# Earlier start of the routed-expert phase: split region padding, first unit fixed to expert 0, unit-order table computed later

A Trainium2 kernel in raw Bass, reviewed for correctness before it was run.

## The reference

~~~python
import numpy as np
import jax
import jax.numpy as jnp
def _softmax(x, axis=-1):
    return jax.nn.softmax(x, axis=axis)
def _gelu(x):
    return jax.nn.gelu(x, approximate=True)
def _silu(x):
    return jax.nn.silu(x)
def _sigmoid(x):
    return jax.nn.sigmoid(x)
def _layernorm(x, axis=-1, eps=1e-05):
    m = jnp.mean(x, axis=axis, keepdims=True)
    v = jnp.var(x, axis=axis, keepdims=True)
    return (x - m) / jnp.sqrt(v + eps)
def _scatter_add(tgt, idx, src, axis=0):
    return tgt.at[idx].add(src)
def _segment_sum(src, seg, n):
    return jax.ops.segment_sum(src, seg, n)
kernel_name = 'mk_gnn_ffn_d1_gnn_r32_8581ef'
def setup_inputs(seed: int=0):
    np.random.seed(seed)
    _w = jnp.asarray
    def _rec_inputs():
        import jax
        import jax.numpy as jnp
        _gk = jax.random.key(seed)
        x = -0.0003713 + 1 * jax.random.normal(jax.random.fold_in(_gk, 1), (3125, 256), jnp.float32)
        src = jax.random.randint(jax.random.fold_in(_gk, 2), (50000,), 0, 3125, jnp.int32)
        dst = jax.random.randint(jax.random.fold_in(_gk, 3), (50000,), 0, 3125, jnp.int32)
        _o = jnp.argsort(dst, stable=True)
        src = src[_o]
        dst = dst[_o]
        return (x, src, dst)
    x, src, dst = _rec_inputs()
    def _L0_gnn_setup():
        import jax, jax.numpy as jnp
        import numpy as np
        N = 50000
        E = 12500
        D_IN = 256
        D_HID = 256
        D_OUT = 256
        def _sage_conv(x, edge_index, W_l, W_r, b):
            src, dst = (edge_index[0], edge_index[1])
            msgs = x[src]
            agg_sum = jax.ops.segment_sum(msgs, dst, num_segments=x.shape[0])
            deg = jax.ops.segment_sum(jnp.ones((edge_index.shape[1],), x.dtype), dst, num_segments=x.shape[0])
            agg = agg_sum / jnp.maximum(deg, 1.0)[:, None]
            return agg @ W_l + x @ W_r + b
        key = jax.random.key(seed)
        ks = jax.random.split(key, 8)
        x = jax.random.normal(ks[0], (N, D_IN), dtype=jnp.float32)
        edge_index = jax.random.randint(ks[1], (2, E), 0, N, dtype=jnp.int64)
        def glorot(k, fan_in, fan_out):
            lim = float(np.sqrt(6.0 / (fan_in + fan_out)))
            return jax.random.uniform(k, (fan_in, fan_out), jnp.float32, -lim, lim)
        return {'x': x, 'edge_index': edge_index, 'W1_l': glorot(ks[2], D_IN, D_HID), 'W1_r': glorot(ks[3], D_IN, D_HID), 'b1': jnp.zeros((D_HID,), jnp.float32), 'W2_l': glorot(ks[4], D_HID, D_OUT), 'W2_r': glorot(ks[5], D_HID, D_OUT), 'b2': jnp.zeros((D_OUT,), jnp.float32)}
    _L0_gnn_all = _L0_gnn_setup()
    _L0_gnn_in = {k: v for k, v in _L0_gnn_all.items() if k in ('W1_l', 'W1_r', 'b1', 'W2_l', 'W2_r', 'b2')}
    del _L0_gnn_all
    def _L0_ffn_setup():
        import jax, jax.numpy as jnp
        import numpy as np
        NUM_EXPERTS = 8
        TOP_K = 2
        B, S, D = (8, 256, 256)
        def _moe(tokens, router_w, w1, b1, w2, b2):
            N = tokens.shape[0]
            E = router_w.shape[0]
            logits = tokens.astype(jnp.float32) @ router_w.astype(jnp.float32).T
            probs = jax.nn.softmax(logits, axis=-1)
            rw, re = jax.lax.top_k(probs, TOP_K)
            if TOP_K > 1:
                rw = rw / jnp.maximum(rw.sum(-1, keepdims=True), 1e-12)
            rw = rw.astype(tokens.dtype)
            combine = jnp.zeros((N, E), tokens.dtype).at[jnp.arange(N)[:, None], re].set(rw)
            out = tokens
            for e in range(E):
                h = jax.nn.gelu(tokens @ w1[e] + b1[e], approximate=False)
                y = h @ w2[e] + b2[e]
                out = out + combine[:, e:e + 1] * y
            return out
        key = jax.random.key(seed)
        ks = jax.random.split(key, 4)
        scale = 1.0 / np.sqrt(D).astype(np.float32)
        return {'input_embeddings': jax.random.normal(ks[0], (B, S, D), jnp.float32), 'router_w': jax.random.normal(ks[1], (NUM_EXPERTS, D), jnp.float32) * scale, 'w1': jax.random.normal(ks[2], (NUM_EXPERTS, D, D), jnp.float32) * scale, 'b1': jnp.zeros((NUM_EXPERTS, D), jnp.float32), 'w2': jax.random.normal(ks[3], (NUM_EXPERTS, D, D), jnp.float32) * scale, 'b2': jnp.zeros((NUM_EXPERTS, D), jnp.float32)}
    _L0_ffn_all = _L0_ffn_setup()
    _L0_ffn_in = {k: v for k, v in _L0_ffn_all.items() if k in ('router_w', 'w1', 'b1', 'w2', 'b2')}
    del _L0_ffn_all
    return {'x': x, 'src': src, 'dst': dst, 'L0_gnn_W1_l': _L0_gnn_in['W1_l'], 'L0_gnn_W1_r': _L0_gnn_in['W1_r'], 'L0_gnn_b1': _L0_gnn_in['b1'], 'L0_gnn_W2_l': _L0_gnn_in['W2_l'], 'L0_gnn_W2_r': _L0_gnn_in['W2_r'], 'L0_gnn_b2': _L0_gnn_in['b2'], 'L0_ffn_router_w': _L0_ffn_in['router_w'], 'L0_ffn_w1': _L0_ffn_in['w1'], 'L0_ffn_b1': _L0_ffn_in['b1'], 'L0_ffn_w2': _L0_ffn_in['w2'], 'L0_ffn_b2': _L0_ffn_in['b2']}
def reference(x, src, dst, L0_gnn_W1_l, L0_gnn_W1_r, L0_gnn_b1, L0_gnn_W2_l, L0_gnn_W2_r, L0_gnn_b2, L0_ffn_router_w, L0_ffn_w1, L0_ffn_b1, L0_ffn_w2, L0_ffn_b2):
    import jax
    import jax.numpy as jnp
    def _L0_gnn_ref(x, edge_index, W1_l, W1_r, b1, W2_l, W2_r, b2):
        import jax, jax.numpy as jnp
        import numpy as np
        N = 50000
        E = 12500
        D_IN = 256
        D_HID = 256
        D_OUT = 256
        def _sage_conv(x, edge_index, W_l, W_r, b):
            src, dst = (edge_index[0], edge_index[1])
            msgs = x[src]
            agg_sum = jax.ops.segment_sum(msgs, dst, num_segments=x.shape[0])
            deg = jax.ops.segment_sum(jnp.ones((edge_index.shape[1],), x.dtype), dst, num_segments=x.shape[0])
            agg = agg_sum / jnp.maximum(deg, 1.0)[:, None]
            return agg @ W_l + x @ W_r + b
        h = _sage_conv(x, edge_index, W1_l, W1_r, b1)
        h = jax.nn.relu(h)
        out = _sage_conv(h, edge_index, W2_l, W2_r, b2)
        return out
    def _L0_ffn_ref(input_embeddings, router_w, w1, b1, w2, b2):
        import jax, jax.numpy as jnp
        import numpy as np
        NUM_EXPERTS = 8
        TOP_K = 2
        B, S, D = (8, 256, 256)
        def _moe(tokens, router_w, w1, b1, w2, b2):
            N = tokens.shape[0]
            E = router_w.shape[0]
            logits = tokens.astype(jnp.float32) @ router_w.astype(jnp.float32).T
            probs = jax.nn.softmax(logits, axis=-1)
            rw, re = jax.lax.top_k(probs, TOP_K)
            if TOP_K > 1:
                rw = rw / jnp.maximum(rw.sum(-1, keepdims=True), 1e-12)
            rw = rw.astype(tokens.dtype)
            combine = jnp.zeros((N, E), tokens.dtype).at[jnp.arange(N)[:, None], re].set(rw)
            out = tokens
            for e in range(E):
                h = jax.nn.gelu(tokens @ w1[e] + b1[e], approximate=False)
                y = h @ w2[e] + b2[e]
                out = out + combine[:, e:e + 1] * y
            return out
        b, s, d = input_embeddings.shape
        tokens = input_embeddings.reshape(b * s, d)
        return _moe(tokens, router_w, w1, b1, w2, b2).reshape(b, s, d)
    edge_index = jnp.stack([src, dst])
    x = x + _L0_gnn_ref(_layernorm(x, axis=-1), edge_index, L0_gnn_W1_l, L0_gnn_W1_r, L0_gnn_b1, L0_gnn_W2_l, L0_gnn_W2_r, L0_gnn_b2)
    x = x + _L0_ffn_ref(_layernorm(x, axis=-1)[None], L0_ffn_router_w, L0_ffn_w1, L0_ffn_b1, L0_ffn_w2, L0_ffn_b2)[0]
    return x
_drawn_inputs = setup_inputs
def setup_inputs(seed=0):
    import zlib
    import numpy as np
    out = dict(_drawn_inputs(seed))
    spreads = {'L0_gnn_b1': (0.0, 0.1),
     'L0_gnn_b2': (0.0, 0.1),
     'L0_ffn_b1': (0.0, 0.378),
     'L0_ffn_b2': (0.0, 0.1)}
    factors = {}
    for name, (base, spread) in spreads.items():
        noise = np.random.default_rng([zlib.crc32(name.encode()), seed]).standard_normal(out[name].shape)
        drawn = base * np.exp(spread * noise) if base else spread * noise
        out[name] = jnp.asarray(drawn.astype(out[name].dtype))
    for name, factor in factors.items():
        out[name] = (out[name] * factor).astype(out[name].dtype)
    return out
~~~

## The kernel before

This version passed the check below.

Parts that the change does not touch are left out, as marked.

~~~python
from contextlib import ExitStack
import concourse.bass as bass
from concourse import mybir
F32 = mybir.dt.float32
F16 = mybir.dt.float16
I32 = mybir.dt.int32
U32 = mybir.dt.uint32
ALU = mybir.AluOpType
ACT = mybir.ActivationFunctionType
AX = mybir.AxisListType
RMAX = bass.bass_isa.ReduceOp.max
P = 128
EPS = 1e-5
EXPONENT_AT = 23
def build(nc, x, src, dst, w1l, w1r, b1, w2l, w2r, b2, router_w, ew1, eb1, ew2, eb2, out):
    N, D = x.shape
    E = src.shape[0]
    KD = D // P
    NT = -(-N // P)
    LAST = N - (NT - 1) * P
    WD = 5
    KEYS = NT * WD
    GW = 8
    HALF = 2
    OF_BANK = 4
    NW = NT * P // WD
    NGROUP = NW // GW
    WPP = P
    NG = NW // WPP
    PARTS = ((0, 3), (3, NG))
    NEED = [-(-(t + 1) * P // (GW * WD)) for t in range(NT)]
    LEAD = 2
    FIRST_GROUPS = NEED[LEAD - 1]
    X_PARTS = ((0, 2), (2, 6), (6, 12), (12, 18), (18, NT - 1), (NT - 1, NT))
    LN_PARTS = ((0, 2), (2, 6), (6, 12), (12, 18), (18, NT))
    DEG_AT = 400
    RUN = 125
    FIRSTS = 4
    CHUNK = FIRSTS * RUN
    NCH = E // CHUNK
    ALL_COLS = 400
    ALL_ROWS = E // ALL_COLS
    AC = NT * P + GW * WD
    SPARE_AT = NT * P
    NE = router_w.shape[0]
    TOPK = 2
    BATCH = 4
    FIRST_OF = (0, 4, 8, 12, 16, 20, 23)
    NB = len(FIRST_OF)
    IN_BATCH = [b - a for a, b in zip(FIRST_OF, FIRST_OF[1:] + (NT,))]
    KEPT = 2 * BATCH
    LAST_AT = (NB - 1) * BATCH + IN_BATCH[-1] - 1
    SUMS = 4
    PAIR = 2 * P
    REGION = N + PAIR + (-(N + PAIR)) % 16
    MAX_PAIRS = (TOPK * N) // PAIR + NE
    UNITS = 4
    MIN_ROUNDS = -(-TOPK * N // (PAIR * UNITS))
    MAX_ROUNDS = -(-MAX_PAIRS // UNITS)
    NTAB = UNITS * MAX_ROUNDS + 4
    MID_BATCH = 3
    XW = D + 8
    COEF, CHOSEN, NODE_ID = D, D + TOPK, D + 2 * TOPK
# ... lines 64 to 66 left out
    with ExitStack() as ctx:
        def sb(name, shape, dt):
            return ctx.enter_context(nc.sbuf_tensor(name, shape, dt))
        def sem(name):
            return ctx.enter_context(nc.semaphore(name))
        bank = [ctx.enter_context(nc.psum_tensor(f"bank{i}", [P, 512], F32)) for i in range(4, 8)]
        counts_ps = ctx.enter_context(nc.psum_tensor("counts_ps", [P, 4, 512], F32))
        z1_dram = nc.dram_tensor("z1_dram", (NT * P, D), F32, kind="Internal").ap()
        z2_dram = nc.dram_tensor("z2_dram", (NT * P, D), F32, kind="Internal").ap()
        y2_dram = nc.dram_tensor("y2_dram", (NT * P, 2 * D), F16, kind="Internal").ap()
        xs_dram = nc.dram_tensor("xs_dram", (NE * REGION + PAIR + TOPK * P, XW), F32, kind="Internal").ap()
# ... lines 78 to 112 left out
        STEP = 4
        STEPS = ALL_COLS // STEP
# ... lines 115 to 219 left out
        FREE_TILES = 2 * KD * D // P
        ew2_sb, eb2_sb = (adj[:, n * NE:(n + 1) * NE, 0:2 * KD * D].bitcast(F32) for n in range(2))
        ew1_sb = adj[:, 2 * NE:3 * NE, 0:2 * KD * D].bitcast(F32)
        assert 3 * NE <= NT and KD == 2
        def ew(of, e, k):
            return of[:, bass.ds(e, 1), k * D:(k + 1) * D].rearrange("p a n -> p (a n)")
        moe_used = [2 * KD * D]
# ... lines 227 to 256 left out
        bound = expert([2 * NE], F32)
        weight = expert([2 * NE], F32)
        skip = expert([NE], F32)
        past = expert([2 * NE, NTAB], F32)
        landed = expert([2 * NE, NTAB], F32)
        skipped = expert([NE, NTAB], F32)
        tab_e = expert([NTAB], F32)
        tab_w = expert([NTAB], F32)
        tab_row = expert([NTAB], F32)
        tab_ef = expert([NTAB], F32)
        tab_ei = expert([NTAB], I32)
        tab_wi = expert([NTAB], I32)
        tab_ri = expert([NTAB], I32)
        nround_i = expert([2], I32)
        names = ["edges_in", "x_in", "w_in", "consts", "iota", "first_ge", "firsts", "chunk_ix", "start_ix",
                 "keys", "keys_tr", "onehot", "counted", "adj_in", "wsq", "wnorm", "wsum", "wroot", "scaled",
                 "var_in", "rstd_in", "normed", "nrm_tr", "nrm_t_in", "projected", "hi_in", "yz_in",
                 "agg", "z_in", "h_in", "y2_out", "zx_taken", "sums_free", "logits_in", "tok_free", "pad_ok",
                 "flag_in", "flag_all", "tri_in", "rw_in", "u_ready", "u_out", "logits", "top", "expd",
                 "masks", "prefix", "slots", "flag_out", "all_in", "all_free", "all_keys", "all_onehot",
                 "all_counted", "y_free", "z2_last", "all_window", "all_kept", "all_done", "deg_eq", "deg_counted", "all_degrees",
                 "held", "pool_held", "pool_step", "z1_in", "table", "ends", "padded", "zeros", "meta_in",
                 "ew_in", "b1_in", "xe_tr", "xe_t_in", "hid", "ge_in", "ye_ps", "ye_in",
                 "ysum_in", "rdeg_in", "w1_in"]
        S = {n: sem(n) for n in names}
        for n in ("next_in", "wl_in", "wr_in", "w2_in", "b_in", "var1_in", "rstd1_in", "rel_in"):
            S[n] = sem(n)
        x1_in = [sem(f"x1_in{c}") for c in range(len(X_PARTS))]
        z_out = [sem(f"z_out{q}") for q in range(2)]
        DIRECT = 2
        CHUNKS = ((0, 5), (5, 10), (10, 15), (15, 20), (20, NT - DIRECT))
        NQ = len(CHUNKS)
        y2_in = [sem(f"y2_in{c}") for c in range(NQ)]
        chain = sem("dve_chain")
        chunk_in = [sem(f"chunk_in{q}") for q in range(2)]
        run_in = [sem(f"run_in{q}") for q in range(2)]
        scattered = [sem(f"scattered{q}") for q in range(2)]
        xe_in = [sem(f"xe_in{s}") for s in range(2)]
        ye_out = [sem(f"ye_out{u}") for u in range(UNITS)]
# ... lines 296 to 307 left out
        lo_at = (counts_ps[0:RUN, 1, 0:sizes[0]], counts_ps[0:RUN, 3, sizes[1]:2 * sizes[1]])
        rel_at = (counts_ps[0:RUN, 2, 0:sizes[0]], counts_ps[0:RUN, 2, 0:sizes[1]])
        def tile_rows(ap, t):
            return ap[bass.ds(t * P, P), :]
        def all_z1(engine):
            for q in range(2):
                engine.wait_ge(z_out[q], 16 * len(range(q, NT, 2)))
        def groups_of(t):
            return range(NEED[t + LEAD - 1], NEED[t + LEAD]) if t + LEAD < NT else range(0)
        def pad_experts(engine, of):
            engine.wait_ge(S["ends"], 1)
            engine.wait_ge(S["zeros"], 1)
            for e in of:
                end = engine.value_load(end_i[0:1, e:e + 1], min_val=e * REGION, max_val=e * REGION + N)
                engine.dma_start(xs_dram[bass.ds(end, PAIR), :].rearrange("(h p) n -> p h n", p=P),
                                 pad_t.rearrange("p (h n) -> p h n", h=1).to_broadcast((P, 2, XW))
                                 ).then_inc(S["padded"], 16)
        @block.sync
        def _(sp):
            def x_part(c):
                lo, hi = X_PARTS[c]
                sp.dma_start(yx[:, lo:hi, :], x[lo * P:hi * P, :].rearrange("(t p) n -> p t n", p=P)
                             ).then_inc(x1_in[c], 16)
            def weights(to, of, done):
                sp.dma_start(to, of.rearrange("(k p) n -> p k n", p=P)).then_inc(S[done], 16)
            x_part(0)
            sp.dma_start(dchunk, chunks).then_inc(S["edges_in"], 16)
# ... lines 335 to 339 left out
            for b, v in ((b1b, b1), (b2b, b2)):
                sp.dma_start(b[:, :], v.rearrange("(a n) -> a n", a=1).to_broadcast((P, D))).then_inc(S["b_in"], 16)
            for c in range(2, len(X_PARTS) - 1):
                x_part(c)
            sp.wait_ge(S["pad_ok"], 1)
# ... lines 345 to 387 left out
            with sp.Fori(0, NE) as e:
                node_tile(e + FREE_TILES)
                sp.wait_ge(S["agg"], NT + FREE_TILES)
                sp.dma_start(ew2_sb[:, bass.ds(e, 1), :].rearrange("p a (k n) -> p (a k) n", n=D),
                             ew2[bass.ds(e, 1), :, :].rearrange("a (k p) n -> p (a k) n", p=P)
                             ).then_inc(S["ew_in"], 16)
                sp.dma_start(ew1_sb[:, bass.ds(e, 1), :].rearrange("p a (k n) -> p (a k) n", n=D),
                             ew1[bass.ds(e, 1), :, :].rearrange("a (k p) n -> p (a k) n", p=P)
                             ).then_inc(S["ew_in"], 16)
                sp.dma_start(ew(eb2_sb, e, 0), eb2[bass.ds(e, 1), :].to_broadcast((P, D))).then_inc(S["ew_in"], 16)
            with sp.Fori(FREE_TILES + NE, NT - 2) as t:
                node_tile(t)
            sp.wait_ge(S["zx_taken"], NT - 1)
            sp.dma_start(zi[:, :], z2_dram[(NT - 1) * P:, :]).then_inc(S["z_in"], 16)
            sp.dma_start(xt[0:LAST, :], x[(NT - 1) * P:N, :]).then_inc(S["x_in"], 16)
            sp.wait_ge(S["u_ready"], NT - 1)
            sp.dma_start(out[(NT - 2) * P:(NT - 1) * P, :], uo).then_inc(S["u_out"], 16)
            sp.wait_ge(S["u_ready"], NT)
            sp.dma_start(out[(NT - 1) * P:, :], uo[0:LAST, :]).then_inc(S["u_out"], 16)
            pad_experts(sp, range(0, NE // 2))
            for u in range(UNITS):
                sp.wait_ge(ye_out[u], 32)
            sp.wait_ge(S["table"], 1)
            def row_of(i):
                return sp.value_load(tab_ri[0:1, bass.ds(i, 1)], min_val=0, max_val=NE * REGION)
            def load_rows(row, s):
                sp.dma_start(xe[s], xs_dram[bass.ds(row, PAIR), :].rearrange("(h p) n -> p h n", p=P)
                             ).then_inc(xe_in[s], 16)
            first_row = row_of(0)
            sp.wait_ge(S["padded"], 16 * NE)
            for q in range(2):
                sp.wait_ge(scattered[q], 16 * TOPK * len(range(q, NT, 2)))
            load_rows(first_row, 0)
            load_rows(row_of(1), 1)
            third_row = row_of(2)
            sp.wait_ge(S["xe_tr"], 1)
            sp.wait_ge(S["meta_in"], 1)
            load_rows(third_row, 0)
            rounds = sp.value_load(nround_i[0:1, 0:1], min_val=MIN_ROUNDS, max_val=MAX_ROUNDS)
            with sp.Fori(0, rounds) as n:
                for u in range(UNITS):
                    i, s = n * UNITS + u, u % 2
                    row = row_of(i + 3)
                    sp.wait_ge(S["xe_tr"], n * UNITS + (u + 2))
                    sp.sem_inc(S["held"], 1)
                    sp.wait_ge(S["meta_in"], n * UNITS + (u + 2))
                    sp.sem_inc(S["held"], 1)
                    load_rows(row, 1 - s)
            for u in range(UNITS):
                sp.wait_ge(ye_out[u], rounds * 32 + 32)
                sp.sem_inc(S["held"], 1)
        @block.gpsimd
        def _(pool):
# ... lines 441 to 443 left out
            g.iota(iota_4[:, :, :], [[1, P], [0, HALF]], base=1, channel_multiplier=0,
                   allow_small_or_imprecise_dtypes=True).then_inc(S["iota"], 1)
            pool.wait_ge(S["consts"], 1)
            g.affine_select(out=ident[:, :], in_=ident[:, :], compare_op=ALU.not_equal, fill=1.0, base=0,
                            pattern=[[-1, P]], channel_multiplier=1).then_inc(S["iota"], 1)
            def root_of(c):
                at = slice(*LN_PARTS[c])
                pool.wait_ge(S["var1_in"], c + 1)
                g.tensor_tensor(ln_scale[:, at], veps[:, at], minus_half[:, at], ALU.pow).then_inc(S["pool_step"], 1)
                pool.wait_ge(S["pool_step"], c + 1)
                g.tensor_tensor(ln_bias[:, at], ln_scale[:, at], nmean[:, at], ALU.mult).then_inc(S["rstd1_in"], 1)
            def run_gathers(part):
                pool.wait_ge(S["start_ix"], part + 1)
                for k in range(*PARTS[part]):
                    for r, v in ((run_d, runs_dst), (run_s, runs_src)):
# ... lines 459 to 462 left out
            root_of(1)
            pool.wait_ge(S["chunk_ix"], 1)
            for part, (lo, hi) in enumerate(PARTS):
                for k in range(lo, hi):
# ... lines 467 to 473 left out
            root_of(4)
            pool.wait_ge(S["flag_in"], len(PARTS))
            g.partition_all_reduce(flag_all[:, :], flag[:, :], P, RMAX).then_inc(S["flag_all"], 1)
            pool.wait_ge(S["counted"], NGROUP)
            g.iota(iota_ei, [[1, NE]], base=0, channel_multiplier=0).then_inc(S["iota"], 1)
            g.iota(iota_j, [[1, NTAB]], base=0, channel_multiplier=0).then_inc(S["iota"], 1)
            pool.wait_ge(S["tri_in"], 1)
            g.affine_select(out=node[:, LAST_AT:LAST_AT + 1], in_=node[:, LAST_AT:LAST_AT + 1], compare_op=ALU.is_ge, fill=0.0,
                            base=LAST - 1, pattern=[[0, 1]], channel_multiplier=-1).then_inc(S["iota"], 1)
            g.iota(spare, [[P, TOPK]], base=NE * REGION + PAIR, channel_multiplier=1,
                   allow_small_or_imprecise_dtypes=True).then_inc(S["iota"], 1)
            pool.wait_ge(S["iota"], 8)
            g.affine_select(out=spare, in_=spare, compare_op=ALU.is_ge, fill=0.0, base=-LAST,
                            pattern=[[0, TOPK]], channel_multiplier=1).then_inc(S["iota"], 1)
            g.iota(meta[:, :, NODE_ID - D:NODE_ID - D + 1], [[P, NB * BATCH], [0, 1]], base=0, channel_multiplier=1,
                   allow_small_or_imprecise_dtypes=True).then_inc(S["iota"], 1)
            g.affine_select(out=tri, in_=tri, compare_op=ALU.is_gt, fill=0.0, base=0,
                            pattern=[[1, P]], channel_multiplier=-1).then_inc(S["iota"], 1)
            def root(t):
                pool.wait_ge(S["var_in"], t + 1)
                g.tensor_tensor(stat[:, 8:9], stat[:, 9:10], stat[:, 10:11], ALU.pow).then_inc(S["rstd_in"], 1)
            def scatter(t, j):
                pool.wait_ge(S["slots"], j + 1)
                pool.sem_inc(S["pool_held"], 1)
                for k in range(TOPK):
                    g.indirect_dma_start(xs_dram, bass.IndirectOffsetOnAxis(
                        ap=slots[:, t * TOPK + k:t * TOPK + k + 1], axis=0),
                        tok[t % KEPT], None).then_inc(scattered[t % 2], 16)
                if 0 < t <= NT - KEPT:
                    pool.wait_ge(scattered[(t - 1) % 2], ((t - 1) // 2 + 1) * (16 * TOPK))
                    pool.sem_inc(S["tok_free"], 1)
            pool.wait_ge(S["zeros"], 1)
            for u in range(UNITS):
                for h in range(2):
                    at = NE * REGION + (2 * u + h) * (PAIR // 8)
                    pool.dma_start(xs_dram[at:at + PAIR // 8, :], pad_t[0:PAIR // 8, :]).then_inc(ye_out[u], 16)
            pool.sem_inc(S["tok_free"], KEPT)
            to_scatter = [(t0 + q, j) for j, t0 in enumerate(FIRST_OF) for q in range(IN_BATCH[j])]
            for t in range(NT):
                if t == NT - 1:
                    scatter(*to_scatter[t - BATCH - 1])
                root(t)
                if BATCH + 2 <= t < NT - 1:
                    scatter(*to_scatter[t - BATCH - 2])
                if t == NT - 2:
                    scatter(*to_scatter[t - BATCH - 1])
            for t, j in to_scatter[NT - BATCH - 1:]:
                scatter(t, j)
            pool.wait_ge(S["table"], 1)
            pool.wait_ge(S["u_out"], 16 * NT)
            rounds = pool.value_load(nround_i[0:1, 0:1], min_val=MIN_ROUNDS, max_val=MAX_ROUNDS)
            with pool.Fori(0, rounds) as n:
                for u in range(UNITS):
                    i = n * UNITS + u
                    before_it = pool.value_load(tab_wi[0:1, bass.ds(i, 1)], min_val=0, max_val=MAX_PAIRS)
                    for q in range(UNITS):
                        pool.wait_ge(ye_out[q], (before_it + (UNITS - 1 - q)) // UNITS * 32 + 32)
                    for h in range(2):
                        pool.wait_ge(S["ye_in"], n * (2 * UNITS) + (2 * u + h + 5))
                        pool.sem_inc(S["pool_held"], 1)
                        g.indirect_dma_start(out, bass.IndirectOffsetOnAxis(ap=ids[u][:, h:h + 1], axis=0), ye[u][:, h, :],
                                             None, bounds_check=N - 1, oob_is_err=False, compute_op=ALU.add
# ... lines 536 to 540 left out
        def group_onehots_now(group, slot):
            for oh, n, of in ((oh_src, P, lo_t), (oh_key, KEYS, key_t)):
                last = nc.vector.tensor_tensor(
                    oh[0:RUN, slot, :].rearrange("p (g k w) -> p g k w", k=n, w=HALF),
                    iota_4[0:RUN, 0:n, :].rearrange("p (g k) w -> p g k w", g=1).to_broadcast((RUN, GW // HALF, n, HALF)),
                    of[0:RUN, bass.ds(group * GW, GW)].rearrange("p (g a w) -> p g a w", a=1, w=HALF
                                                                 ).to_broadcast((RUN, GW // HALF, n, HALF)), ALU.is_equal)
# ... lines 548 to 567 left out
        def _(dve):
# ... lines 569 to 589 left out
            def stats(c, begun=0):
# ... lines 591 to 596 left out
                v.tensor_scalar(veps[:, lo:hi], mv[:, lo:hi, 1:2].rearrange("p t a -> p (t a)"), EPS, None, ALU.add
                                ).then_inc(S["var1_in"], 1)
            def split_y(t, out_, scale, bias=None, root_to=zt[:, :], of=bank[1]):
                dve.wait_ge(S["hi_in"], t + 1)
                last = v.scalar_tensor_tensor(out_[0], of[:, 0:D], scale, out_[1], ALU.mult, ALU.subtract)
# ... lines 602 to 642 left out
            def keys(part):
# ... lines 644 to 648 left out
                v.scalar_tensor_tensor(flag[0:WPP, 2 + lo:2 + hi], rel[:, g_, RUN - 1:RUN].rearrange("p g a -> p (g a)"),
                                       float(WD), not_end[:, g_], ALU.is_le, ALU.mult).then_inc(S["flag_in"], 1)
            def turned_keys(part):
                lo, hi = PARTS[part]
# ... lines 653 to 665 left out
            dve.wait_ge(S["wnorm"], 1)
            v.tensor_reduce(scl[:, 0:1], counts_ps[:, 0, 0:D], AX.X, ALU.max).then_inc(S["wsum"], 1)
            dve.wait_ge(S["wroot"], 1)
            link(v.tensor_scalar(scl[:, 6:7], scl[:, 8:9], float(D) ** 0.5, None, ALU.mult))
# ... lines 670 to 696 left out
            v.tensor_reduce(scl[:, 3:4], counts_ps[:, 2, 0:D], AX.X, ALU.max)
            v.tensor_reduce(scl[:, 4:5], b1sq, AX.X, ALU.add).then_inc(S["wsum"], 1)
            stats(3, 3)
            split(6)
# ... lines 701 to 830 left out
            v.tensor_scalar(pad_t[:, NODE_ID:NODE_ID + 1], meta[:, 0:1, NODE_ID - D:NODE_ID - D + 1]
                            .rearrange("p t c -> p (t c)"), float(NT * P), None, ALU.add).then_inc(S["zeros"], 1)
            link(v.tensor_copy(iota_e, iota_ei))
            link(v.tensor_scalar(base_e, iota_e, float(REGION), None, ALU.mult))
# ... lines 835 to 902 left out
            def place(j):
# ... lines 904 to 907 left out
                if j == NB - 1:
                    link(last)
                    v.tensor_copy(end_i, base_e).then_inc(S["ends"], 1)
                for k in range(TOPK):
                    last = v.tensor_tensor(posm.rearrange("p (t k) e -> p t k e", k=TOPK)[:, :, k, :],
# ... lines 913 to 918 left out
                if j == NB - 1:
                    at = (IN_BATCH[j] - 1) * TOPK
                    link(v.scalar_tensor_tensor(slot_f[:, at:at + TOPK], slot_f[:, at:at + TOPK], node[:, LAST_AT:LAST_AT + 1],
                                                spare, ALU.mult, ALU.add))
                v.tensor_copy(slots[:, FIRST_OF[j] * TOPK:(FIRST_OF[j] + BATCH) * TOPK], slot_f).then_inc(S["slots"], 1)
            for t in range(NT):
                x2_and_var(t)
# ... lines 926 to 933 left out
                if t % BATCH == 2 and 0 < j < NB - 1:
                    if j == MID_BATCH:
                        link(v.scalar_tensor_tensor(mid_f[:, 0, :], iota_e, -float(REGION), base_e, ALU.mult, ALU.add))
                        v.tensor_copy(mid_i[:, 0, :], mid_f[:, 0, :])
                        link(v.tensor_scalar(mid_i[:, 1, :], mid_f[:, 0, :], float(PAIR - 1), None, ALU.add))
                        link(v.tensor_scalar(mid_i, mid_i, PAIR.bit_length() - 1, None, ALU.logical_shift_right))
                        v.tensor_copy(mid, mid_i)
                if t == FIRST_OF[NB - 1]:
                    choose(NB - 2)
            choose(NB - 1)
            place(NB - 1)
            dve.wait_ge(S["agg"], 2 * NT)
            link(v.scalar_tensor_tensor(cnt, iota_e, -float(REGION), base_e, ALU.mult, ALU.add))
            link(v.tensor_scalar(nt_i, cnt, float(PAIR - 1), None, ALU.add))
            link(v.tensor_scalar(nt_i, nt_i, PAIR.bit_length() - 1, None, ALU.logical_shift_right))
            v.tensor_copy(jf, iota_j)
            link(v.tensor_copy(cum[0], nt_i))
            for n, d in enumerate((1, 2, 4)):
                v.tensor_copy(cum[n + 1][:, 0:d], cum[n][:, 0:d])
                link(v.tensor_tensor(cum[n + 1][:, d:NE], cum[n][:, d:NE], cum[n][:, 0:NE - d], ALU.add))
            total = cum[3][:, NE - 1:NE]
            v.tensor_copy(bound[:, 0:NE], cum[3])
            v.tensor_copy(bound[:, 2 * NE - 1:], total)
            v.tensor_tensor(bound[:, NE:2 * NE - 1], cum[3][:, 0:NE - 1], mid[:, 0, 1:NE], ALU.add)
            v.tensor_copy(weight[:, 0:NE], mid[:, 1, :])
            v.tensor_tensor(weight[:, NE:], cum[0], mid[:, 1, :], ALU.subtract)
            v.tensor_scalar(skip, cum[0], -1.0, REGION / PAIR, ALU.mult, ALU.add)
            link(v.tensor_scalar(nround_i[:, 1:2], total, float(UNITS - 1), None, ALU.add))
            def over(a, n):
                return a.rearrange("p (e a) -> p e a", a=1).to_broadcast((P, n, NTAB))
            link(v.tensor_tensor(past, jf.rearrange("p (a j) -> p a j", a=1).to_broadcast((P, 2 * NE, NTAB)),
                                 over(bound, 2 * NE), ALU.is_ge))
            v.tensor_reduce(tab_e, past[:, 0:NE, :].rearrange("p e j -> p j e"), AX.X, ALU.add)
            link(v.tensor_tensor(skipped, past[:, 0:NE, :], over(skip, NE), ALU.mult))
            v.tensor_reduce(tab_row, skipped.rearrange("p e j -> p j e"), AX.X, ALU.add)
            link(v.tensor_tensor(landed, past, over(weight, 2 * NE), ALU.mult))
            v.tensor_scalar(tab_ef, tab_e, float(NE - 1), None, ALU.min)
            link(v.tensor_reduce(tab_w, landed.rearrange("p e j -> p j e"), AX.X, ALU.add))
            link(v.tensor_tensor(tab_row, tab_row, jf, ALU.add))
            v.tensor_scalar(tab_ri, tab_row, float(PAIR), float(NE * REGION), ALU.mult, ALU.min)
            v.tensor_copy(tab_ei, tab_ef)
            v.tensor_copy(tab_wi, tab_w)
            v.tensor_scalar(nround_i[:, 0:1], nround_i[:, 1:2], UNITS.bit_length() - 1, None, ALU.logical_shift_right).then_inc(S["table"], 1)
            dve.wait_ge(S["ew_in"], 16 * 3 * NE)
            dve.wait_ge(S["table"], 1)
            rounds = dve.value_load(nround_i[0:1, 0:1], min_val=MIN_ROUNDS, max_val=MAX_ROUNDS)
            def keep_meta(i, s, arrived):
                dve.wait_ge(xe_in[s], arrived)
                v.tensor_copy(halves(tab_id[:, bass.ds(i * 2, 2)]), xe[s][:, :, NODE_ID:NODE_ID + 1])
                for h in range(2):
                    last = v.scalar_tensor_tensor(match[s][h], xe[s][:, h, CHOSEN:NODE_ID], tab_ef[:, bass.ds(i, 1)],
                                                  xe[s][:, h, COEF:CHOSEN], ALU.is_equal, ALU.mult,
                                                  accum_out=tab_c[:, bass.ds(i * 2 + h, 1)])
                last.then_inc(S["meta_in"], 1)
            def result(i, n, u):
                s = u % 2
                e = dve.value_load(tab_ei[0:1, bass.ds(i, 1)], min_val=0, max_val=NE - 1)
                dve.wait_ge(S["meta_in"], n * UNITS + (u + 1))
                dve.wait_ge(ye_out[u], n * 32 + 32)
                dve.sem_inc(S["held"], 1)
                v.tensor_copy(ids[u], tab_id[:, bass.ds(i * 2, 2)])
                dve.wait_ge(S["ye_in"], n * (2 * UNITS) + (2 * u + 2))
                dve.wait_ge(S["ye_ps"], n * UNITS + (u + 1))
                v.tensor_tensor(ysum[s], y_ps[s], ew(eb2_sb, e, 0).rearrange("p (h n) -> p h n", h=1)
                                .to_broadcast((P, 2, D)), ALU.add).then_inc(S["ysum_in"], 1)
            def keep_w1(i, s):
                e = dve.value_load(tab_ei[0:1, bass.ds(i, 1)], min_val=0, max_val=NE - 1)
                v.tensor_copy(w1_of[s].rearrange("p k n -> p (k n)"),
                              ew1_sb[:, bass.ds(e, 1), :].rearrange("p a n -> p (a n)")).then_inc(S["w1_in"], 1)
            keep_w1(0, 0)
            keep_w1(1, 1)
            keep_meta(0, 0, 16)
            keep_meta(1, 1, 16)
            dve.wait_ge(S["hid"], 1)
            keep_w1(2, 0)
            keep_meta(2, 0, 32)
            with dve.Fori(0, rounds) as n:
                for u in range(UNITS):
                    result(n * UNITS + u, n, u)
                    keep_w1(n * UNITS + (u + 3), 1 - u % 2)
                    keep_meta(n * UNITS + (u + 3), 1 - u % 2, n * 32 + 16 * ((u + 3) // 2 + 1))
        @block.tensor
        def _(pe):
            te = nc.tensor
            pe.wait_ge(S["consts"], 2)
            def norms(q):
                for k in range(KD):
                    last = te.matmul(counts_ps[:, q, 0:D], ones, wsq[q][:, k, :], start=(k == 0), stop=(k == KD - 1))
                return last
            def turn(t):
                pe.wait_ge(S["normed"], t + 1)
# ... lines 1025 to 1164 left out
            phase2(0)
            pe.wait_ge(S["rdeg_in"], 1)
            for t in range(1, NT - 1):
                phase2(t)
# ... lines 1169 to 1206 left out
            for t in range(1, NT):
                if t > 1:
                    pe.wait_ge(S["sums_free"], max(1, t - SUMS + 2))
                between = {}
                if t >= 2:
# ... lines 1212 to 1223 left out
            def turn_rows(s, arrived):
                pe.wait_ge(xe_in[s], arrived)
                for h in range(2):
                    for k in range(KD):
                        last = te.transpose(xt_ps[s][:, k * PAIR + h * P:k * PAIR + (h + 1) * P],
                                            xe[s][:, h, k * P:(k + 1) * P], ident[:, :])
                last.then_inc(S["xe_tr"], 1)
            def hidden(i, s):
                pe.wait_ge(S["w1_in"], i + 1)
                pe.wait_ge(S["xe_t_in"], i + 1)
                for m in range(KD):
                    for k in range(KD):
                        last = te.matmul(hid_ps[s][:, m * PAIR:(m + 1) * PAIR], w1_of[s][:, k, m * P:(m + 1) * P],
                                         xe_t[s][:, k * PAIR:(k + 1) * PAIR], start=(k == 0), stop=(k == KD - 1))
                last.then_inc(S["hid"], 1)
            def result(i, s):
                e = pe.value_load(tab_ei[0:1, bass.ds(i, 1)], min_val=0, max_val=NE - 1)
                pe.wait_ge(S["ge_in"], i + 1)
                pe.wait_ge(S["ysum_in"], i + 1)
                for h in range(2):
                    for m in range(KD):
                        last = te.matmul(y_ps[s][:, h, :], ge_t[s][:, m * PAIR + h * P:m * PAIR + (h + 1) * P],
                                         ew(ew2_sb, e, m), start=(m == 0), stop=(m == KD - 1))
                last.then_inc(S["ye_ps"], 1)
            pe.wait_ge(S["table"], 1)
            rounds = pe.value_load(nround_i[0:1, 0:1], min_val=MIN_ROUNDS, max_val=MAX_ROUNDS)
            turn_rows(0, 16)
            turn_rows(1, 16)
            hidden(0, 0)
            turn_rows(0, 32)
            hidden(1, 1)
            pe.wait_ge(S["ew_in"], 16 * 3 * NE)
            pe.sem_inc(S["ysum_in"], 2)
            with pe.Fori(0, rounds) as n:
                for u in range(UNITS):
                    i, s = n * UNITS + u, u % 2
                    result(i, s)
                    hidden(i + 2, s)
                    turn_rows(1 - s, n * 32 + 16 * ((u + 3) // 2 + 1))
        @block.scalar
        def _(act):
            a = nc.scalar
            def square(q, of, done):
                act.wait_ge(S[done], 16)
                a.activation(wsq[q], of, ACT.Square).then_inc(S["wsq"], 1)
            def norm_x(t):
                c = next(n for n, (lo, hi) in enumerate(LN_PARTS) if lo <= t < hi)
# ... lines 1271 to 1280 left out
            def turn(t, func):
                act.wait_ge(S["nrm_tr"], t + 1)
                act.wait_ge(S["projected"], t)
                a.activation(nrm_t[:, :], bank[0][:, 0:D], func).then_inc(S["nrm_t_in"], 1)
            def high(t, to, scale, of=bank[1]):
                act.wait_ge(S["projected"], t + 1)
                a.activation(to, of[:, 0:D], ACT.Copy, scale=scale).then_inc(S["hi_in"], 1)
            def outputs(t):
                act.wait_ge(S["projected"], t + 1)
# ... lines 1290 to 1350 left out
            for t in range(NT):
# ... lines 1352 to 1360 left out
                if t == NT - DIRECT:
# ... lines 1362 to 1365 left out
                    for k in range(KD):
                        act.dma_start(b1_t[:, k, :], eb1[:, k * P:(k + 1) * P].rearrange("e p -> p e")
                                      ).then_inc(S["b1_in"], 16)
            for t in range(NT - DIRECT, NT):
                if t == NT - 1:
# ... lines 1371 to 1379 left out
                a.activation(nrm_t[:, :], bank[0][:, 0:D], ACT.Copy).then_inc(S["nrm_t_in"], 1)
            def powers(j):
                act.wait_ge(S["top"], j + 1)
                a.activation(ex, less, ACT.Exp).then_inc(S["expd"], 1)
            act.wait_ge(S["counted"], NGROUP)
            for t in range(NT):
                phase3(t)
                if t + 1 in FIRST_OF or t == NT - 1:
                    powers(max(n for n in range(NB) if FIRST_OF[n] <= t))
            pad_experts(act, range(NE // 2, NE))
            act.wait_ge(S["table"], 1)
            rounds = act.value_load(nround_i[0:1, 0:1], min_val=MIN_ROUNDS, max_val=MAX_ROUNDS)
            a.activation(scl[:, 14:15], scl[:, 8:9], ACT.Gelu)
            act.wait_ge(S["b1_in"], 16 * KD)
            def turn_rows(i, s):
                act.wait_ge(S["xe_tr"], i + 1)
                a.activation(xe_t[s], xt_ps[s], ACT.Copy).then_inc(S["xe_t_in"], 1)
            def gelu(i, s):
                e = act.value_load(tab_ei[0:1, bass.ds(i, 1)], min_val=0, max_val=NE - 1)
                act.wait_ge(S["hid"], i + 1)
                for m in range(KD):
                    last = a.activation(ge_t[s][:, m * PAIR:(m + 1) * PAIR], hid_ps[s][:, m * PAIR:(m + 1) * PAIR], ACT.Gelu,
                                        bias=b1_t[:, m, bass.ds(e, 1)])
                last.then_inc(S["ge_in"], 1)
            def weigh(i, n, u):
                s = u % 2
                act.wait_ge(S["ysum_in"], i + 3)
                act.wait_ge(ye_out[u], n * 32 + 32)
                for h in range(2):
                    a.activation(ye[u][:, h, :], ysum[s][:, h, :], ACT.Copy, scale=tab_c[:, bass.ds(i * 2 + h, 1)]
                                 ).then_inc(S["ye_in"], 1)
            act.sem_inc(S["ye_in"], 4)
            turn_rows(0, 0)
            turn_rows(1, 1)
            gelu(0, 0)
            turn_rows(2, 0)
            gelu(1, 1)
            with act.Fori(0, rounds) as n:
                for u in range(UNITS):
                    i, s = n * UNITS + u, u % 2
                    weigh(i, n, u)
                    gelu(i + 2, s)
                    turn_rows(i + 3, 1 - s)
_INS = ["x", "src", "dst", "L0_gnn_W1_l", "L0_gnn_W1_r", "L0_gnn_b1", "L0_gnn_W2_l", "L0_gnn_W2_r", "L0_gnn_b2",
        "L0_ffn_router_w", "L0_ffn_w1", "L0_ffn_b1", "L0_ffn_w2", "L0_ffn_b2"]
def kernel(**inputs):
# ... lines 1426 to 1431 left out
    for name in _INS:
        a = _np.ascontiguousarray(inputs[name])
        arrays[f"in_{name}"] = a
        args.append(nc.dram_tensor(f"in_{name}", a.shape, _mybir.dt.from_np(a.dtype), kind="ExternalInput").ap())
    out = nc.dram_tensor("out_0", arrays["in_x"].shape, F32, kind="ExternalOutput").ap()
# ... lines 1437 to 1441 left out
~~~

## The change

The change shortens the gap between the router and the expert loop. Every expert gets at least one unit, so unit 0 always belongs to expert 0: its rows, transposes and first-layer weights can start before the unit table exists. SP pads only experts 0 to 3 before the first row load, and ACT pads experts 4 to 7 behind SP's pads. The part of the table that only GpSimd needs (`tab_wi`) moves after the `table` signal and gets its own semaphore, `order_in`.

~~~diff
--- before.py
+++ after.py
@@ -276,9 +276,9 @@
                  "masks", "prefix", "slots", "flag_out", "all_in", "all_free", "all_keys", "all_onehot",
                  "all_counted", "y_free", "z2_last", "all_window", "all_kept", "all_done", "deg_eq", "deg_counted", "all_degrees",
                  "held", "pool_held", "pool_step", "z1_in", "table", "ends", "padded", "zeros", "meta_in",
                  "ew_in", "b1_in", "xe_tr", "xe_t_in", "hid", "ge_in", "ye_ps", "ye_in",
-                 "ysum_in", "rdeg_in", "w1_in"]
+                 "ysum_in", "rdeg_in", "w1_in", "order_in"]
         S = {n: sem(n) for n in names}
         for n in ("next_in", "wl_in", "wr_in", "w2_in", "b_in", "var1_in", "rstd1_in", "rel_in"):
             S[n] = sem(n)
         x1_in = [sem(f"x1_in{c}") for c in range(len(X_PARTS))]
@@ -313,16 +313,15 @@
             for q in range(2):
                 engine.wait_ge(z_out[q], 16 * len(range(q, NT, 2)))
         def groups_of(t):
             return range(NEED[t + LEAD - 1], NEED[t + LEAD]) if t + LEAD < NT else range(0)
-        def pad_experts(engine, of):
-            engine.wait_ge(S["ends"], 1)
-            engine.wait_ge(S["zeros"], 1)
-            for e in of:
-                end = engine.value_load(end_i[0:1, e:e + 1], min_val=e * REGION, max_val=e * REGION + N)
-                engine.dma_start(xs_dram[bass.ds(end, PAIR), :].rearrange("(h p) n -> p h n", p=P),
-                                 pad_t.rearrange("p (h n) -> p h n", h=1).to_broadcast((P, 2, XW))
-                                 ).then_inc(S["padded"], 16)
+        FIRST_PADS = 4
+        def end_of(engine, e):
+            return engine.value_load(end_i[0:1, e:e + 1], min_val=e * REGION, max_val=e * REGION + N)
+        def pad_rows(engine, end):
+            engine.dma_start(xs_dram[bass.ds(end, PAIR), :].rearrange("(h p) n -> p h n", p=P),
+                             pad_t.rearrange("p (h n) -> p h n", h=1).to_broadcast((P, 2, XW))
+                             ).then_inc(S["padded"], 16)
         @block.sync
         def _(sp):
             def x_part(c):
                 lo, hi = X_PARTS[c]
@@ -403,27 +402,30 @@
             sp.wait_ge(S["u_ready"], NT - 1)
             sp.dma_start(out[(NT - 2) * P:(NT - 1) * P, :], uo).then_inc(S["u_out"], 16)
             sp.wait_ge(S["u_ready"], NT)
             sp.dma_start(out[(NT - 1) * P:, :], uo[0:LAST, :]).then_inc(S["u_out"], 16)
-            pad_experts(sp, range(0, NE // 2))
+            sp.wait_ge(S["ends"], 1)
+            sp.wait_ge(S["zeros"], 1)
+            for e in range(FIRST_PADS):
+                pad_rows(sp, end_of(sp, e))
             for u in range(UNITS):
                 sp.wait_ge(ye_out[u], 32)
-            sp.wait_ge(S["table"], 1)
             def row_of(i):
                 return sp.value_load(tab_ri[0:1, bass.ds(i, 1)], min_val=0, max_val=NE * REGION)
             def load_rows(row, s):
                 sp.dma_start(xe[s], xs_dram[bass.ds(row, PAIR), :].rearrange("(h p) n -> p h n", p=P)
                              ).then_inc(xe_in[s], 16)
-            first_row = row_of(0)
-            sp.wait_ge(S["padded"], 16 * NE)
             for q in range(2):
                 sp.wait_ge(scattered[q], 16 * TOPK * len(range(q, NT, 2)))
-            load_rows(first_row, 0)
+            sp.wait_ge(S["padded"], 16 * FIRST_PADS)
+            load_rows(0, 0)
+            sp.wait_ge(S["table"], 1)
             load_rows(row_of(1), 1)
             third_row = row_of(2)
             sp.wait_ge(S["xe_tr"], 1)
             sp.wait_ge(S["meta_in"], 1)
             load_rows(third_row, 0)
+            sp.wait_ge(S["padded"], 16 * NE)
             rounds = sp.value_load(nround_i[0:1, 0:1], min_val=MIN_ROUNDS, max_val=MAX_ROUNDS)
             with sp.Fori(0, rounds) as n:
                 for u in range(UNITS):
                     i, s = n * UNITS + u, u % 2
@@ -519,8 +521,9 @@
                     scatter(*to_scatter[t - BATCH - 1])
             for t, j in to_scatter[NT - BATCH - 1:]:
                 scatter(t, j)
             pool.wait_ge(S["table"], 1)
+            pool.wait_ge(S["order_in"], 1)
             pool.wait_ge(S["u_out"], 16 * NT)
             rounds = pool.value_load(nround_i[0:1, 0:1], min_val=MIN_ROUNDS, max_val=MAX_ROUNDS)
             with pool.Fori(0, rounds) as n:
                 for u in range(UNITS):
@@ -939,13 +942,16 @@
                         link(v.tensor_scalar(mid_i, mid_i, PAIR.bit_length() - 1, None, ALU.logical_shift_right))
                         v.tensor_copy(mid, mid_i)
                 if t == FIRST_OF[NB - 1]:
                     choose(NB - 2)
+            dve.wait_ge(S["ew_in"], 16 * 3 * NE)
+            v.tensor_copy(w1_of[0].rearrange("p k n -> p (k n)"), ew1_sb[:, 0:1, :].rearrange("p a n -> p (a n)")
+                          ).then_inc(S["w1_in"], 1)
             choose(NB - 1)
             place(NB - 1)
             dve.wait_ge(S["agg"], 2 * NT)
             link(v.scalar_tensor_tensor(cnt, iota_e, -float(REGION), base_e, ALU.mult, ALU.add))
-            link(v.tensor_scalar(nt_i, cnt, float(PAIR - 1), None, ALU.add))
+            link(v.tensor_scalar(nt_i, cnt, 1.0, float(PAIR - 1), ALU.max, ALU.add))
             link(v.tensor_scalar(nt_i, nt_i, PAIR.bit_length() - 1, None, ALU.logical_shift_right))
             v.tensor_copy(jf, iota_j)
             link(v.tensor_copy(cum[0], nt_i))
             for n, d in enumerate((1, 2, 4)):
@@ -960,22 +966,24 @@
             v.tensor_scalar(skip, cum[0], -1.0, REGION / PAIR, ALU.mult, ALU.add)
             link(v.tensor_scalar(nround_i[:, 1:2], total, float(UNITS - 1), None, ALU.add))
             def over(a, n):
                 return a.rearrange("p (e a) -> p e a", a=1).to_broadcast((P, n, NTAB))
-            link(v.tensor_tensor(past, jf.rearrange("p (a j) -> p a j", a=1).to_broadcast((P, 2 * NE, NTAB)),
-                                 over(bound, 2 * NE), ALU.is_ge))
+            def j_over(n):
+                return jf.rearrange("p (a j) -> p a j", a=1).to_broadcast((P, n, NTAB))
+            link(v.tensor_tensor(past[:, 0:NE, :], j_over(NE), over(bound[:, 0:NE], NE), ALU.is_ge))
             v.tensor_reduce(tab_e, past[:, 0:NE, :].rearrange("p e j -> p j e"), AX.X, ALU.add)
             link(v.tensor_tensor(skipped, past[:, 0:NE, :], over(skip, NE), ALU.mult))
-            v.tensor_reduce(tab_row, skipped.rearrange("p e j -> p j e"), AX.X, ALU.add)
-            link(v.tensor_tensor(landed, past, over(weight, 2 * NE), ALU.mult))
+            link(v.tensor_reduce(tab_row, skipped.rearrange("p e j -> p j e"), AX.X, ALU.add))
             v.tensor_scalar(tab_ef, tab_e, float(NE - 1), None, ALU.min)
-            link(v.tensor_reduce(tab_w, landed.rearrange("p e j -> p j e"), AX.X, ALU.add))
             link(v.tensor_tensor(tab_row, tab_row, jf, ALU.add))
             v.tensor_scalar(tab_ri, tab_row, float(PAIR), float(NE * REGION), ALU.mult, ALU.min)
             v.tensor_copy(tab_ei, tab_ef)
-            v.tensor_copy(tab_wi, tab_w)
             v.tensor_scalar(nround_i[:, 0:1], nround_i[:, 1:2], UNITS.bit_length() - 1, None, ALU.logical_shift_right).then_inc(S["table"], 1)
-            dve.wait_ge(S["ew_in"], 16 * 3 * NE)
+            def order_of_units():
+                link(v.tensor_tensor(past[:, NE:, :], j_over(NE), over(bound[:, NE:], NE), ALU.is_ge))
+                link(v.tensor_tensor(landed, past, over(weight, 2 * NE), ALU.mult))
+                link(v.tensor_reduce(tab_w, landed.rearrange("p e j -> p j e"), AX.X, ALU.add))
+                v.tensor_copy(tab_wi, tab_w).then_inc(S["order_in"], 1)
             dve.wait_ge(S["table"], 1)
             rounds = dve.value_load(nround_i[0:1, 0:1], min_val=MIN_ROUNDS, max_val=MAX_ROUNDS)
             def keep_meta(i, s, arrived):
                 dve.wait_ge(xe_in[s], arrived)
@@ -999,10 +1007,10 @@
             def keep_w1(i, s):
                 e = dve.value_load(tab_ei[0:1, bass.ds(i, 1)], min_val=0, max_val=NE - 1)
                 v.tensor_copy(w1_of[s].rearrange("p k n -> p (k n)"),
                               ew1_sb[:, bass.ds(e, 1), :].rearrange("p a n -> p (a n)")).then_inc(S["w1_in"], 1)
-            keep_w1(0, 0)
             keep_w1(1, 1)
+            order_of_units()
             keep_meta(0, 0, 16)
             keep_meta(1, 1, 16)
             dve.wait_ge(S["hid"], 1)
             keep_w1(2, 0)
@@ -1244,13 +1252,13 @@
                     for m in range(KD):
                         last = te.matmul(y_ps[s][:, h, :], ge_t[s][:, m * PAIR + h * P:m * PAIR + (h + 1) * P],
                                          ew(ew2_sb, e, m), start=(m == 0), stop=(m == KD - 1))
                 last.then_inc(S["ye_ps"], 1)
-            pe.wait_ge(S["table"], 1)
-            rounds = pe.value_load(nround_i[0:1, 0:1], min_val=MIN_ROUNDS, max_val=MAX_ROUNDS)
             turn_rows(0, 16)
             turn_rows(1, 16)
             hidden(0, 0)
+            pe.wait_ge(S["table"], 1)
+            rounds = pe.value_load(nround_i[0:1, 0:1], min_val=MIN_ROUNDS, max_val=MAX_ROUNDS)
             turn_rows(0, 32)
             hidden(1, 1)
             pe.wait_ge(S["ew_in"], 16 * 3 * NE)
             pe.sem_inc(S["ysum_in"], 2)
@@ -1385,13 +1393,12 @@
             for t in range(NT):
                 phase3(t)
                 if t + 1 in FIRST_OF or t == NT - 1:
                     powers(max(n for n in range(NB) if FIRST_OF[n] <= t))
-            pad_experts(act, range(NE // 2, NE))
-            act.wait_ge(S["table"], 1)
-            rounds = act.value_load(nround_i[0:1, 0:1], min_val=MIN_ROUNDS, max_val=MAX_ROUNDS)
             a.activation(scl[:, 14:15], scl[:, 8:9], ACT.Gelu)
-            act.wait_ge(S["b1_in"], 16 * KD)
+            act.wait_ge(S["zeros"], 1)
+            act.wait_ge(S["ends"], 1)
+            ends = [end_of(act, e) for e in range(FIRST_PADS, NE)]
             def turn_rows(i, s):
                 act.wait_ge(S["xe_tr"], i + 1)
                 a.activation(xe_t[s], xt_ps[s], ACT.Copy).then_inc(S["xe_t_in"], 1)
             def gelu(i, s):
@@ -1408,10 +1415,18 @@
                 for h in range(2):
                     a.activation(ye[u][:, h, :], ysum[s][:, h, :], ACT.Copy, scale=tab_c[:, bass.ds(i * 2 + h, 1)]
                                  ).then_inc(S["ye_in"], 1)
             act.sem_inc(S["ye_in"], 4)
+            for q in range(2):
+                act.wait_ge(scattered[q], 16 * TOPK * len(range(q, NT, 2)))
+            act.wait_ge(S["padded"], 16 * FIRST_PADS)
+            for end in ends:
+                pad_rows(act, end)
             turn_rows(0, 0)
             turn_rows(1, 1)
+            act.wait_ge(S["b1_in"], 16 * KD)
+            act.wait_ge(S["table"], 1)
+            rounds = act.value_load(nround_i[0:1, 0:1], min_val=MIN_ROUNDS, max_val=MAX_ROUNDS)
             gelu(0, 0)
             turn_rows(2, 0)
             gelu(1, 1)
             with act.Fori(0, rounds) as n:
~~~

## The check

The check is the build for the chip, then a run in the instruction-level simulator with its race detector on. The run must end, and the outputs must be finite and agree with the reference within bounds. The ways it can end:

A. it passes
B. a data race: two accesses to the same memory (SBUF, PSUM or DRAM) that nothing orders, a PSUM bank conflict among them
C. a semaphore race: a wait that different increments can meet, or an increment or clear that is not ordered with a wait and can change what the wait sees
D. deadlock or hang: instructions wait on each other for ever, whether the build finds the cycle, the simulator stops, or the run times out
E. NaN or inf turns up in an output or on the way
F. wrong values: finite, but they differ from the reference by more than the check allows
G. a read of memory that was never written or still holds another tile's data, or an access out of bounds
H. the build refuses the kernel: no space, an operand or instruction that the hardware rules do not allow, or a check of the builder such as low-precision accumulation
I. the chip stops the program with an error

## The review, before the run

**Padding against row loads (`xs_dram`).** SP pads experts 0–3, then waits for both `scattered` totals and for `padded >= 64` before `load_rows(0, 0)`.
- With `ALU.max` 1.0, every expert owns at least one unit, so unit j belongs to an expert ≤ j. Units 0, 1 and 2 therefore lie in the regions of experts 0–2, which are already padded.
- Unit 3 and later are loaded in the loop, behind `sp.wait_ge(S["padded"], 16 * NE)`.
- ACT's pads touch [end, end+256) of experts 4–7. REGION is 3392 ≥ 3125+256, so no pad leaves its region. They are disjoint from the three early loads, although those loads now run beside them. This holds if the detector resolves register addresses at run time.

**`padded` counts.** SP contributes 4×16 = 64. ACT issues its pads only after its own wait for 64, so its increments cannot help meet SP's wait for 64. The total is 128 and the last wait is 128.

**Unit 0 and table size.** An empty expert now costs one unit. With k empty experts the bound is (6250 + 8·255 + k)/256 < 33, so MAX_PAIRS = 32 and NTAB = 36 still hold. Row 0 is right even for an empty expert 0, because its pad then starts at row 0.

**DVE chain.**
- `tab_e` reaches `tab_ef` across linked instructions. `tab_row` is now linked before its in-place add. `tab_ef` reaches `tab_ei` across the link on that add, the same pattern as the `cum` steps.
- `order_of_units` writes the upper half of `past`, links, then writes `landed` and `tab_w` with links. `tab_wi` increments `order_in`, and GpSimd waits for it before reading `tab_wi`, whose only reader it is.

**Early `w1_of[0]` copy.**
- The `ew_in` wait for 384 matches 24 DMAs of 16, all issued by SP before the last node tiles. It cannot block.
- `w1_in` still counts one per unit. `keep_w1(2, 0)` overwrites slot 0 only after `hid >= 1`.
- The copy now precedes `dve.wait_ge(S["agg"], 2 * NT)`. If `w1_of` sits in `adj` columns past 1024, it relies on `x2_and_var(NT - 1)` having consumed the last aggregation, which must precede it in DVE order.
- It also precedes `choose(NB - 1)`, so an alias with a buffer used by the last router tile would race. The allocation is not shown.

**`xe[0]` and PSUM before `table`.** The first load follows `u_ready` = NT and all scatters. Those follow the last `slots` increment, the final DVE instruction of `place(NB - 1)`. All earlier aggregation, logits and prefix reads are upstream of that. The DVE work left before `table` uses SBUF only, so `turn_rows` and `hidden(0, 0)` meet no PSUM reader they did not meet before.

**Buffer reuse.** `xe[0]` is reloaded after `xe_tr >= 1` and `meta_in >= 1`. `xt_ps[0]` is rewritten after `hidden(0, 0)` has waited for `xe_t_in >= 1`. Both are unchanged.

**Deadlock trace.**
- SP loads unit 0, waits for `table`, then loads unit 1.
- DVE raises `table`, copies weights for unit 1, computes the order, then raises `meta_in`.
- PE needs `w1_in` 1 and `xe_t_in` 1 for `hid` 1. ACT supplies `xe_t_in` after pads that depend only on SP's pads and the scatters.
- ACT has finished its last `powers` before it waits for the scatters. No cycle appears.

**ACT.** The dummy Gelu reads `scl[:, 8:9]`, which is ordered through earlier DVE signals. `end_of` follows `ends`. `tab_ei` and `b1_t` are read after `table` and `b1_in`. Four end values stay in registers longer, which is a small build risk.

**Shapes.** `ew1_sb[:, 0:1, :]` and `w1_of[0]` both flatten to 512 fp32. `bass.ds(0, PAIR)` uses an integer start, like other calls here. One extra semaphore brings the visible total to about 117, under the 256 on the core, of which some are reserved.

**Least trusted place.** The early copy into `w1_of[0]`, because its storage cannot be seen. The previous copy point does not depend on the `tok` scatters or the `uo` output DMAs either, so an alias with those would already have raced.

Chances: A 83%, B 7%, C 3%, D 2%, E 0.5%, F 1%, G 1%, H 2%, I 0.5%.
Forecast: A.

## The result

The version passed the check. It also gave the right result on a Trainium2 chip.

## Why

**Fixed first unit.** `load_rows(0, 0)` and the copy from `ew1_sb[:, 0:1, :]` both assume that unit 0 belongs to expert 0, and the load also assumes that it starts at row 0. The line that makes this true for every routing is `link(v.tensor_scalar(nt_i, cnt, 1.0, float(PAIR - 1), ALU.max, ALU.add))`. A count of 0 becomes 1 + 255 = 256, which the shift by 8 turns into one unit, and counts of 1 or more give the same result as before.

Without `ALU.max`, an empty expert 0 would give unit 0 to a later expert in the table. Its rows and first-layer weights would still come from expert 0. The runs do not show whether any expert was empty, so this branch may not have been exercised.

**Table size.** With k empty experts the unit count is at most (6250 + 8·255 + k)/256, which is below 33. MAX_PAIRS is 24 + 8 = 32 and NTAB is 36. The highest table index read in the loops is 31 + 3 = 34.

**Padding.** Each expert has at least one unit, so units 0, 1 and 2 lie in experts 0 to 2. `sp.wait_ge(S["padded"], 16 * FIRST_PADS)` means 64, and SP issues exactly four pads before it. ACT waits for the same 64 before `pad_rows(act, end)`, so its increments cannot stand in for a missing one of SP's.

Had ACT issued its pads without that wait, 64 could have been made up of mixed increments. A row load could then have read rows that SP's pads had not yet written. Units from 3 on are loaded after `sp.wait_ge(S["padded"], 16 * NE)`, which is 128.

ACT's pads now run beside SP's first loads. REGION is 3392, and a pad ends at most at row 3125 + 256 = 3381 of its region. Pads for experts 4 to 7 therefore never touch rows of experts 0 to 2. The detector accepted this.

**Early weights.** `dve.wait_ge(S["ew_in"], 16 * 3 * NE)` waits for 384, the sum of 8 trips with three loads of 16 each. In SP's code that loop precedes the node tiles that DVE's last trips need, so the wait cannot block SP. PE's `hidden(0, 0)` waits for `w1_in` at 1, and slot 0 is overwritten by `keep_w1(2, 0)` only after `hid` reaches 1.

**Split table.** `tab_wi` is now written after `table`. Its visible reader is GpSimd, which has the new `pool.wait_ge(S["order_in"], 1)`. Leaving that wait out would let `value_load` on `tab_wi` run against the DVE write.

Removing the linked `landed` and `tab_w` steps from between the `tab_row` reduction and its in-place add also removed the links that ordered them. The change puts `link` on the reduction itself.

**Work before `table`.** `xe_in[0]` no longer implies `table`. It still follows the scatters, which follow the last `slots` increment at the end of `place(NB - 1)`. The visible DVE work between that point and `table` is arithmetic on the expert tables, so PE's first transposes meet no later PSUM reader there.

**Progress.** SP loads unit 0 and then waits for `table`. DVE raises `table` before its `keep_meta(0, 0, 16)`, which waits on SP's load. ACT's last `powers` stands before its wait on the scatters, so DVE can finish the routing.

**Not settled.** The storage behind `w1_of`, `xe` and the expert PSUM views is on lines left out, as is the body of `x2_and_var`. That the early copy clashes with nothing there rests on the passing run.

## On a chip

The simulator pass leaves open how the new overlap of ACT's pads with SP's first row loads behaves under real DMA timing; the chip run gave the right result, but it shows only the interleavings that occurred. The Trainium skill's page "DMA: Bandwidth & Descriptors" says that only a full completion count shows that data has landed; the `padded` waits in the code keep to that.

## The review in hindsight

The forecast of A was right. The deciding step was tying `ALU.max` to the padding order: "unit j belongs to an expert ≤ j", which makes four pads enough for the three loads issued before the full wait. The second was the count on `padded`: because ACT waits for 64 before it adds anything, 64 can come only from SP's pads. A count of totals alone would not have shown that.

The review also followed the changed link on `tab_row`, and replaced the lost `table` dependency of the first load with the chain through `scattered` and `slots`.

Its least trusted place, the early copy into `w1_of[0]`, was a fair doubt, because the allocation is on lines left out. Its proviso on the pads, "if the detector resolves register addresses at run time", could not be closed from the code shown; the pass shows only that the detector raised nothing there. No real flaw stands out.

## What to carry to other kernels

When work is started before the table that describes it, look for the line that makes the assumed entry true for all data, here the minimum of one unit, and recompute every bound it raises. When two engines add to one semaphore and a wait sits at a partial count, check that the second engine cannot add before that count is reached. When a late part of a computation moves behind its signal, give each of its readers a new wait and see whether a removed step carried an ordering for its neighbours.
